# A change to a kernel

A Trainium2 kernel in raw Bass. Each change is traced through the code before it is run; then its result is given, and at the end why.

## The inputs

From the reference program:

~~~python
kernel_name = 'mk_prb_d1_jaxref_r8_1b6516'
~~~

The reference program's inputs, by name, type and shape:

~~~text
L0_attn_hidden_states: float32 [8, 256, 256]
L0_attn_W_in: float32 [256, 8512]
L0_attn_conv_w: float32 [4352, 4]
L0_attn_conv_b: float32 [4352]
L0_attn_A: float32 [64]
L0_attn_D: float32 [64]
L0_attn_dt_bias: float32 [64]
L0_attn_norm_w: float32 [4096]
L0_attn_W_out: float32 [4096, 256]
L0_ffn_W1: float32 [6, 1024, 256]
L0_ffn_B1: float32 [6, 1024]
L0_ffn_W2: float32 [6, 256, 1024]
L0_ffn_B2: float32 [6, 256]
L0_ffn_LN_G: float32 [5, 256]
L0_ffn_LN_B: float32 [5, 256]
~~~

## The kernel

This version passes the check below. Parts that the changes do not touch are left out, as marked.

~~~python
from collections import namedtuple
from contextlib import ExitStack
import concourse.bass as bass
from concourse import mybir
F32 = mybir.dt.float32
F32R = mybir.dt.float32r
ALU = mybir.AluOpType
ACT = mybir.ActivationFunctionType
P = 128
SEQ = 256
NSEQ = 8
TOK = NSEQ * SEQ
TILES = TOK // P
DM = 256
KD = DM // P
DI = 4096
NCT = DI // P
PAIRS = NCT // 2
HD = 64
HPT = P // HD
NH = DI // HD
TAPS = 4
BLK = 512
NB = TOK // BLK
TPB = BLK // P
SPB = BLK // SEQ
LW = SEQ + P
HID = 1024
KH = HID // P
NL = 6
EPS = 1e-5
TINY = 1.2e-38
CAP = 80.0
BG_BLOCK = NB - 1
HB = 4
LAG = 2
SPLITS = 3
# ... lines 38 to 46 stand in the diff
    scratch = lambda name, shape, dt=F32: nc.dram_tensor(name, shape, dt, kind="Internal").ap()
    dram = Scratch(cs=scratch("cs_rows", [NH, TOK]), xn=scratch("xn_rows", [TOK, DM]),
                   xs=scratch("xn_split", [2, P, KD, TOK]),
                   wsplit=scratch("w_split", [NCT, P, 2, 2 * KD * P]),
                   osplit=scratch("o_split", [PAIRS, P, 2, 2 * DM]),
                   decs=scratch("dec_units", [NCT, P, SPB * HPT * LW]),
                   fin=scratch("ffn_rows", [TOK, DM]))
    tiled = lambda ap: ap.rearrange("(t p) d -> p t d", p=P)
    with ExitStack() as ctx:
        def sb(name, shape, dt=F32):
            return ctx.enter_context(nc.sbuf_tensor(name, shape, dt))
        ident = sb("ident", [P, P])
        xhi = sb("xhi", [P, KD, TOK], F32R)
        xlo = sb("xlo", [P, KD, TOK], F32R)
        gmat = sb("gmat", [P, NSEQ, LW])
        tokpar = sb("tokpar", [P, TILES, NH])
# ... lines 63 to 81 stand in the diff
        sb = lambda name, shape, dt=F32: ctx.enter_context(nc.sbuf_tensor("prep_" + name, shape, dt))
        sem = lambda name: ctx.enter_context(nc.semaphore("prep_" + name))
        hid = sb("hid", [P, TILES, DM])
        stats = sb("stats", [P, TILES, 6])
        mv = sb("mv", [P, TILES, 2])
        vare = sb("vare", [P, TILES])
        rstd = sb("rstd", [P, TILES])
        mhalf = sb("mhalf", [P, TPB])
# ... lines 90 to 102 left out
        wraw = sb("wraw", [P, 2 * KD * P])
        whi = sb("whi", [P, 2 * KD, P], F32R)
        wlo = sb("wlo", [P, 2 * KD, P], F32R)
        conv = sb("conv", [P, TAPS + 1])
        w1tiles = first.raw[:, 0:KD * HID].rearrange("p (k m) -> p k m", k=KD)
# ... lines 108 to 124 left out
        hi_done = sem("hi_done")
# ... lines 126 to 135 left out
        u_done = sem("u_done")
# ... lines 137 to 151 left out
        tr_done = sem("tr_done")
        tr_copied = sem("tr_copied")
        tokpar_done = sem("tokpar_done")
        block = ctx.enter_context(nc.Block())
        @block.sync
        def _(sp):
            for b in range(NB):
                sp.dma_start(hid[:, b * TPB:(b + 1) * TPB, :],
                             tiled(hidden)[:, b * TPB:(b + 1) * TPB, :]).then_inc(hid_in[b], 16)
                if b == 0:
                    sp.dma_start(ident[:], ident_in).then_inc(const_in, 16)
                if b == 1:
                    sp.dma_start(bc_raw, w_bcdt).then_inc(bc_in, 16)
            for dst, src in ((par, dt_par), (cbc, conv_bc), (mask, mask_in)):
# ... lines 166 to 172 stand in the diff
                             hid[:, b * TPB:(b + 1) * TPB, :]).then_inc(xn_out, 16)
            sp.wait_ge(cs_done, NSEQ)
            sp.dma_start(dram.cs, dtcs[HD:P, :]).then_inc(cs_out, 16)
            sp.wait_ge(xn_out, 16 * NB)
            sp.wait_ge(cs_out, 16)
        @block.gpsimd
        def _(pool):
            pool.memset(mhalf[:], -0.5).then_inc(mhalf_set, 1)
            pool.memset(tiny[:], TINY).then_inc(tiny_set, 1)
            pool.wait_ge(mhalf_set, 1)
            for b in range(NB):
                pool.wait_ge(vare_done, b + 1)
                pool.tensor_tensor(rstd[:, b * TPB:(b + 1) * TPB], vare[:, b * TPB:(b + 1) * TPB],
                                   mhalf[:], ALU.pow).then_inc(rstd_done, 1)
                if b == 1:
                    pool.wait_ge(bc_hi_done, 1)
                    pool.tensor_tensor(bc_lo[:], bc_raw, bc_hi[:].bitcast(F32),
                                       ALU.subtract).then_inc(bc_split, 1)
            pool.wait_ge(w_hi_done, 1)
            pool.tensor_tensor(wlo[:].rearrange("p k m -> p (k m)"), wraw[:],
                               whi[:].rearrange("p k m -> p (k m)").bitcast(F32),
                               ALU.subtract).then_inc(w_lo_done, 1)
            pool.memset(ones[:], 1.0).then_inc(ones_set, 1)
            for b in range(NB):
                c = slice(b * BLK, (b + 1) * BLK)
                pool.wait_ge(ln_done, b + 1)
                pool.tensor_tensor(u[:, c], w[:, c], u[:, c], ALU.subtract).then_inc(log_done, 1)
                pool.wait_ge(log_done, b + 1)
                pool.wait_ge(v_done, b + 1)
                pool.tensor_tensor(u[:, c], v[:, c], u[:, c], ALU.add
                                   ).then_inc(softplus_done, 1)
            for j in range(KH):
                pool.wait_ge(first.hi_done, j + 1)
                hj = slice(j * P, (j + 1) * P)
                pool.tensor_tensor(first.lo[:, :, hj], w1tiles[:, :, hj],
                                   first.hi[:, :, hj].bitcast(F32),
                                   ALU.subtract).then_inc(first.split, 1)
            for b in range(NB):
                t = slice(b * TPB, (b + 1) * TPB)
                pool.wait_ge(tr_copied, b + 1)
                pool.tensor_tensor(tokpar[:, t, :], tokraw[:, t, 0:NH], tokraw[:, t, NH:],
                                   ALU.add).then_inc(tokpar_done, 1)
        @block.tensor
        def _(pe):
# ... lines 217 to 280 left out
        def _(act):
            def conv0(n):
                m, b = n // NB, n % NB
                act.wait_ge(proj_done, NB + n + 1)
                act.activation(bct[:, m, b * BLK:(b + 1) * BLK], bank[(NB + n) % 8][:], ACT.Identity,
                               bias=cbc[:, m, TAPS:TAPS + 1],
                               scale=cbc[:, m, TAPS - 1:TAPS]).then_inc(conv0_done, 1)
            for b in range(NB):
                if b == 1:
                    act.wait_ge(bc_in, 16)
                    act.copy(bc_hi[:], bc_raw).then_inc(bc_hi_done, 1)
                for k in range(KD):
                    act.wait_ge(xt_done, KD * b + k + 1)
# ... lines 294 to 300 stand in the diff
                c = slice(b * BLK, (b + 1) * BLK)
                act.wait_ge(proj_done, b + 1)
                act.activation(u[:, c], bank[b][:], ACT.Abs, bias=par[:, 0:1]).then_inc(abs_done, 1)
                act.activation(v[:, c], bank[b][:], ACT.Relu, bias=par[:, 0:1]).then_inc(v_done, 1)
                for j in (2 * b, 2 * b + 1):
                    hj = slice(j * P, (j + 1) * P)
                    act.copy(first.hi[:, :, hj], w1tiles[:, :, hj]).then_inc(first.hi_done, 1)
# ... lines 308 to 331 left out
            for b in range(NB):
                c = slice(b * BLK, (b + 1) * BLK)
                act.wait_ge(softplus_done, b + 1)
                act.activation(dtcs[0:HD, c], u[0:HD, c], ACT.Ln,
                               bias=tiny[0:HD, :]).then_inc(logdt_done, 1)
# ... lines 337 to 351 left out
        def _(dve):
# ... lines 353 to 439 left out
def project(pe, dst, w_hi, w_lo, xhi, xlo, b):
    cols = slice(b * BLK, (b + 1) * BLK)
# ... lines 442 to 445 left out
def load_rows(sp, cs_dram, srow, srow_in, c, b):
    for h in range(HPT):
        sp.dma_start(srow[:, b, h, :],
                     cs_dram[HPT * c + h:HPT * c + h + 1, b * BLK:(b + 1) * BLK]
                     .partition_broadcast(P)).then_inc(srow_in[b], 16)
def conv_tap(dve, dst, src, weight, k):
    d = dst.rearrange("p (s t) -> p s t", t=SEQ)
    s = src.rearrange("p (s t) -> p s t", t=SEQ)
    return dve.scalar_tensor_tensor(d[:, :, k:SEQ], s[:, :, 0:SEQ - k], weight, d[:, :, k:SEQ],
                                    ALU.mult, ALU.add)
def wait_past(eng, sem, count):
# ... lines 457 to 494 stand in the diff
        srow_in = [sem(f"srow_in{i}") for i in range(NB - 1)]
# ... lines 496 to 505 left out
        floor_set = sem("floor_set")
# ... lines 507 to 517 left out
        o_added = sem("o_added")
# ... lines 519 to 537 stand in the diff
                sp.dma_start(wlo[:, e].rearrange("p k m -> p (k m)").bitcast(F32), dram.wsplit[c][:, 1]).then_inc(w_in[e], 16)
            def load_o(q):
                e = q % 2
                sp.dma_start(ohi[:, e].rearrange("p e d -> p (e d)").bitcast(F32), dram.osplit[q][:, 0]).then_inc(o_in[e], 16)
                sp.dma_start(olo[:, e].rearrange("p e d -> p (e d)").bitcast(F32), dram.osplit[q][:, 1]).then_inc(o_in[e], 16)
# ... lines 543 to 557 stand in the diff
                if c + 1 < NCT:
                    for b in range(COMPUTED):
                        sp.wait_ge(dec_done, SPB * (COMPUTED * c + b + 1))
                        load_rows(sp, dram.cs, srow, srow_in, c + 1, b)
                        if b == 1 and 1 <= c < NCT - 2:
                            sp.wait_ge(conv_done, NB * (c + 1))
                            sp.dma_start(conv[:, c % 2], conv_par[c + 2]).then_inc(conv_in[c % 2], 16)
                            sp.wait_ge(pz_done, NB * (c + 1))
                            load_w(c + 2)
# ... lines 567 to 572 stand in the diff
                if c % 2 and c >= 5:
# ... lines 574 to 576 left out
            sp.dma_start(fin, tiled(dram.fin)).then_inc(fin_in, 16)
            for b in range(NB):
                sp.wait_ge(out_rows, TPB * (b + 1))
# ... lines 580 to 587 stand in the diff
                if not 0 <= c < NCT:
# ... lines 589 to 591 left out
                pool.tensor_tensor(glo[:, t.par, cols(b)], yg[:, b, :],
# ... lines 593 to 609 left out
            def step(c):
# ... lines 611 to 624 left out
            steps(step)
            pool.wait_ge(pool_set, 2)
            for half in range(2):
# ... lines 628 to 639 stand in the diff
                    pe.wait_ge(conv_done, NB * t.c + b - 1)
                else:
                    wait_past(pe, z_done, NB * t.c + b - 1)
                project(pe, pa[b % 2], whi[:, t.par, 0:KD], wlo[:, t.par, 0:KD], xhi, xlo,
# ... lines 644 to 665 left out
            def outputs(c, b, s):
# ... lines 667 to 678 left out
                for j, i, m in ((0, slice(o, o + SEQ), slice(0, SEQ)),
                                (1, slice(o + P, o + SEQ), slice(SEQ, LW))):
                    for h in range(HPT):
                        hp = slice(h * HD, (h + 1) * HD)
                        last = pe.matmul(py[b % 2][hp, i], xtok[:, b % 2, 2 * s + j, hp],
                                         ring(c, b)[:, s, h, m], start=(j == 0), stop=(j == 1))
                last.then_inc(y_done, 1)
            def output_rows(c, k):
# ... lines 687 to 692 stand in the diff
                wait_past(pe, o_added, 2 * NB * q + 2 * b + i - 1)
                for t in (2 * i, 2 * i + 1):
                    dst = po[i][:, (t % 2) * DM:(t % 2 + 1) * DM]
                    r = slice((b * TPB + t) * P, (b * TPB + t + 1) * P)
# ... lines 697 to 712 left out
            def step(c):
# ... lines 714 to 737 left out
                output_rows(c - 1, 0)
# ... lines 739 to 747 stand in the diff
                t = tile_of(c)
# ... lines 749 to 753 left out
                act.activation(xt[t.par][:, cols(b)], pa[b % 2], ACT.Identity,
                               bias=conv[:, t.par, TAPS:TAPS + 1],
                               scale=conv[:, t.par, TAPS - 1:TAPS]).then_inc(conv0_done, 1)
# ... lines 757 to 770 left out
            def decays(c, b, s):
# ... lines 772 to 782 left out
                for h in range(HPT):
                    act.activation(ring(c, b)[:, s, h, P:SEQ], srow[:, b, h, i1:i1 + P], ACT.Exp,
                                   bias=tokpar[:, tile, HPT * c + h:HPT * c + h + 1], scale=-1.0)
                d = ring(c, b)[:, s].rearrange("p h (k i) -> p h k i", i=P)[:, :, 0:3:2, :]
                act.activation(d, d, ACT.Exp, scale=-1.0).then_inc(dec_done, 1)
            def square(c, b):
# ... lines 789 to 793 left out
                if c == 0:
                    act.activation(sqacc[:, cols(b)], yg[:, b, :], ACT.Square).then_inc(sq_done, 1)
# ... lines 796 to 798 left out
            def copy_tokens(c, b):
                if not 0 <= c < NCT:
# ... lines 801 to 806 stand in the diff
                         ).then_inc(xtok_copied, 1)
            def high(c, b):
# ... lines 809 to 813 left out
                act.copy(ghi[:, t.par, cols(b)], yg[:, b, :]).then_inc(ghi_done, 1)
            def step(c):
# ... lines 816 to 842 left out
                silu_x(c + 1, 1)
# ... lines 844 to 851 stand in the diff
                t = tile_of(c)
                before, done = [(conv0_done, tap1_done), (tap1_done, tap2_done),
                                (tap2_done, conv_done)][k - 1]
# ... lines 855 to 862 stand in the diff
                t = tile_of(c)
                i0 = s * SEQ
                if s == 0:
                    dve.wait_ge(srow_in[b], 16 * HPT * (t.c + 1))
                wait_past(dve, y_done, SPB * (NB * (t.c - 1) + b) + s + 1)
                for h in range(HPT):
                    first = SEQ if s == 0 else P
                    for j, i, k in ((0, slice(i0, i0 + first), slice(0, first)),
                                    (1, slice(i0 + P, i0 + SEQ), slice(SEQ, LW))):
# ... lines 872 to 898 left out
            def add_rows(c, k):
# ... lines 900 to 902 left out
                m = 2 * NB * q + 2 * b + i
# ... lines 904 to 909 stand in the diff
                    dve.tensor_tensor(rows, po[i][:], rows, ALU.add).then_inc(o_added, 1)
            def mean_squares(half):
                t = slice(half * TILES // 2, (half + 1) * TILES // 2)
                dve.wait_ge(ms_done, half + 1)
                dve.tensor_scalar(meansq[:, t], pt[:, t], 1.0 / DI, EPS, ALU.mult,
                                  ALU.add).then_inc(ms_copied, 1)
# ... lines 916 to 922 left out
            def step(c):
# ... lines 924 to 952 left out
                taps(c + 2, 1, 3)
# ... lines 954 to 987 stand in the diff
        p3 = ps("p3")
        floor = ps("floor")
        rows2 = [p2[t // 2][:, t % 2 * DM:(t % 2 + 1) * DM] for t in range(TPB)]
# ... lines 991 to 997 stand in the diff
        w2_split = sem("w2_split")
        grow_in = sem("grow_in")
        brow_done = sem("brow_done")
        first_done = sem("first_done")
        gelu_done = sem("gelu_done")
# ... lines 1003 to 1025 stand in the diff
        oraw_in = sem("bg_oraw_in")
        scaled_o = sem("bg_scaled_o")
        bhi_done = sem("bg_hi_done")
        blo_done = sem("bg_lo_done")
        split_out = [sem(f"bg_split_out{i}") for i in range(SPLITS)]
        bg_arg_done = sem("bg_arg_done")
# ... lines 1032 to 1041 stand in the diff
            n, j = max(m, 0) // KH, m % KH
            i = table.get((n % NB, j)) if m >= 0 else None
# ... lines 1044 to 1054 left out
        def before(l, b):
            if b == 0:
                return (l - 1, NB - 1) if l else None
            return (l, b - 1) if l < NL - 1 else None
# ... lines 1059 to 1066 stand in the diff
                             ).then_inc(split_out[n % SPLITS], 16)
                sp.dma_start(shape(dst[:, 1]), low.bitcast(F32)).then_inc(split_out[n % SPLITS], 16)
            def stored(n):
                sp.wait_ge(split_out[n % SPLITS], 32 * (n // SPLITS + 1))
            def load_w(c):
                sp.dma_start(wraw[:, c % SPLITS], w_xz[c]).then_inc(wraw_in[c % SPLITS], 16)
            def load_o(q):
                sp.dma_start(oraw[:], w_out[q]).then_inc(oraw_in, 16)
# ... lines 1075 to 1081 left out
            sp.dma_start(grow[:, 2, :], b2[0:1, :].partition_broadcast(P)).then_inc(grow_in, 16)
            sp.dma_start(res[:], tiled(dram.xn)).then_inc(res_in, 16)
            load_srow(1)
            sp.dma_start(gbc[:], ln_cols).then_inc(const_in, 16)
# ... lines 1086 to 1088 left out
            load_o(0)
# ... lines 1090 to 1096 stand in the diff
                                             b2[l + 1:l + 2, :])):
                        sp.dma_start(grow[:, i, :], row.partition_broadcast(P)).then_inc(grow_in, 16)
                    sp.dma_start(w2raw[:], w2[l + 1]).then_inc(w2_in, 16)
                if l == 0 and j == 3:
                    cols = slice(b * BLK, (b + 1) * BLK)
# ... lines 1102 to 1130 left out
                for s in range(SPB):
                    for k in units(m, s + 3):
                        sp.wait_ge(bg_g_done, SPB * k + s + 1)
                        sp.dma_start(dram.decs[k][:, s * HPT * LW:(s + 1) * HPT * LW],
                                     unit[:, k % 2, s].rearrange("p h i -> p (h i)")
                                     ).then_inc(unit_out[k % 2][s], 16)
            slots(step)
            for s in range(SPB):
                sp.wait_ge(unit_out[0][s], 8 * NCT)
# ... lines 1140 to 1158 stand in the diff
                pool.tensor_tensor(w1lo[:, :, hj], w1tiles[:, :, hj], w1hi[:, :, hj].bitcast(F32),
                                   ALU.subtract).then_inc(w1_split, 1)
            def w2_lo(l, j):
                pool.wait_ge(w2_hi_done, KH * l + j + 1)
# ... lines 1163 to 1194 left out
            def step(m, l, b, j):
# ... lines 1196 to 1219 left out
                if l == NL - 1 and (b, j) in HIDDEN_SLOTS:
                    i = HIDDEN_SLOTS.index((b, j))
                    r = res[:, i * TPB:(i + 1) * TPB, :]
                    pool.wait_ge(hid_in[i % 2], 16 * (i // 2 + 1))
# ... lines 1224 to 1231 stand in the diff
                    pe.wait_ge(w1_split, KH * l + j + 1)
                if j == 0 and l:
                    pe.wait_ge(xlo_done, KD * (n - NB + 1))
                wait_past(pe, hlo_done, KH * n + j - HB + 1)
                hj = slice(j * P, (j + 1) * P)
                project(pe, p1[j % HB][:], w1hi[:, :, hj], w1lo[:, :, hj], xhi, xlo,
                        b).then_inc(first_done, 1)
            def transposes(l, b, k):
                n = NB * l + b
                if k == 0:
                    pe.wait_ge(norm_done, TPB * (n + 1))
                wait_past(pe, xlo_done, KD * n + k)
                for t in range(TPB):
                    last = pe.transpose(p3[:, t * P:(t + 1) * P],
                                        u[:, b % 2, t, k * P:(k + 1) * P], ident[:])
                last.then_inc(tr_done, 1)
            def second_product(l, b, j):
                n = NB * l + b
                if b == 0:
                    pe.wait_ge(w2_split, KH * l + j + 1)
                pe.wait_ge(hlo_done, KH * n + j + 1)
                for t in range(TPB):
                    if j == 0 and t % 2 == 0:
                        wait_past(pe, u_done, TPB * (n - 1) + t + 2)
                    dst = rows2[t]
                    k = slice(t * P, (t + 1) * P)
                    pe.matmul(dst, hhi[:, j, k], w2hi[:, j, :], start=(j == 0 and t % 2 == 0), stop=False)
                    pe.matmul(dst, hhi[:, j, k], w2lo[:, j, :], start=False, stop=False)
# ... lines 1260 to 1268 stand in the diff
                elif l < NL - 1:
# ... lines 1270 to 1278 stand in the diff
                act.wait_ge(first_done, m + 1)
                act.activation(p1[j % HB][:], p1[j % HB][:], ACT.Gelu,
                               bias=b1c[:, j:j + 1]).then_inc(gelu_done, 1)
                act.wait_ge(gelu_done, m + 1)
                wait_past(act, second_done, m - KH + 1)
                act.copy(hhi[:, j, :], p1[j % HB][:]).then_inc(hhi_done, 1)
            def x_hi(l, b, k):
# ... lines 1286 to 1289 left out
                act.copy(xhi[:, k, b * BLK:(b + 1) * BLK], p3[:]).then_inc(xhi_done, 1)
            def w1_hi(l, j):
                hj = slice(j * P, (j + 1) * P)
                act.copy(w1hi[:, :, hj], w1tiles[:, :, hj]).then_inc(w1_hi_done, 1)
# ... lines 1294 to 1300 stand in the diff
                act.wait_ge(wraw_in[k % SPLITS], 16 * ((k - 1) // SPLITS + 1))
                wait_past(act, split_out[n % SPLITS], 32 * (n // SPLITS))
                act.copy(bhi[:, n % SPLITS], wraw[:, k % SPLITS]).then_inc(bhi_done, 1)
            def split_o(k):
                n, q = splits(k), k // 2
                act.wait_ge(oraw_in, 16 * (q + 1))
                for e in range(2):
                    act.activation(oraw[:, e, 0:DM], oraw[:, e, 0:DM], ACT.Identity,
                                   scale=oraw[:, e, DM:DM + 1]).then_inc(scaled_o, 1)
# ... lines 1310 to 1313 left out
            def decays(k):
                act.wait_ge(bg_arg_done, SPB * (k + 1))
# ... lines 1316 to 1319 left out
            for j in range(KH):
                hidden_tile(0, 0, j)
                w2_hi(0, j)
# ... lines 1323 to 1329 stand in the diff
                    biases(l + 1)
                if b < NB - 1:
# ... lines 1332 to 1336 left out
                if b == 3 and not last:
                    act.wait_ge(second_done, KH * (NB * l + b) + j + 1)
# ... lines 1339 to 1345 left out
                    if k % 2:
                        split_o(k)
# ... lines 1348 to 1355 stand in the diff
                dve.tensor_tensor(hlo[:, j, :], p1[j % HB][:], hhi[:, j, :].bitcast(F32),
                                  ALU.subtract).then_inc(hlo_done, 1)
            def sums(l, b):
                n = NB * l + b
                dve.wait_ge(res_done, n + 1)
                if n >= 2:
                    dve.wait_ge(tr_done, KD * (n - 1))
                    dve.wait_ge(res_done, NB + n - 1)
# ... lines 1364 to 1383 left out
            def x_full(l, b, k):
# ... lines 1385 to 1387 left out
                dve.wait_ge(tr_done, KD * n + k + 1)
                col = 2 * KD * l + k
                dve.tensor_scalar(p3[:], p3[:], gbc[:, col:col + 1],
                                  gbc[:, col + KD:col + KD + 1], ALU.mult,
                                  ALU.add).then_inc(xf_done, 1)
            def x_lo(l, b, k):
                n = NB * l + b
                dve.wait_ge(xhi_done, KD * n + k + 1)
# ... lines 1396 to 1408 stand in the diff
                wait_past(dve, unit_out[k % 2][s], 16 * (k // 2))
                for hd in range(HPT):
                    i0 = s * SEQ
                    for jt, i, seg in ((0, slice(i0, i0 + SEQ), slice(0, SEQ)),
                                       (1, slice(i0 + P, i0 + SEQ), slice(SEQ, LW))):
# ... lines 1414 to 1420 left out
            dve.memset(floor[:, 0:1], -CAP).then_inc(floor_set, 1)
            dve.wait_ge(floor_set, 1)
            for j in range(KH - LAG):
                h_lo(j)
            def step(m, l, b, j):
                last = l == NL - 1
                prior = before(l, b)
                if j == 0:
# ... lines 1429 to 1435 stand in the diff
                    x_lo(*older(l, b), 1)
                if prior and j == 1:
                    normalised(*prior)
                if m + KH - LAG < NL * NB * KH:
# ... lines 1440 to 1444 left out
                for s in range(SPB):
# ... lines 1446 to 1452 stand in the diff
    from concourse.bass_utils import run_bass_kernel_spmd
    a = {k: np.asarray(v) for k, v in inputs.items()}
    def cols(x, n):
# ... lines 1456 to 1459 left out
    conv = np.concatenate([a["L0_attn_conv_w"], a["L0_attn_conv_b"][:, None]], axis=1)
    conv = conv.reshape(NCT + 2, P, TAPS + 1)
    w1 = a["L0_ffn_W1"].transpose(0, 2, 1).reshape(NL, KD, P, HID).transpose(0, 2, 1, 3)
# ... lines 1463 to 1465 left out
    ln_cols = np.stack([a["L0_ffn_LN_G"].reshape(NL - 1, KD, P), a["L0_ffn_LN_B"].reshape(NL - 1, KD, P)],
                       axis=1)
    arrays = dict(
        hidden=a["L0_attn_hidden_states"].reshape(TOK, DM),
        w_bcdt=np.concatenate([dt, dt, bc], axis=2),
        w_xz=xz.transpose(2, 0, 1, 3).reshape(NCT, P, 2 * KD * P),
        conv_par=conv[:NCT],
        d_par=np.repeat(a["L0_attn_D"], HD).reshape(NCT, P, 1),
        conv_bc=np.moveaxis(conv[NCT:], 0, 1),
        dt_par=np.stack([np.tile(a["L0_attn_dt_bias"], 2), np.tile(a["L0_attn_A"], 2)], axis=1),
        w_out=np.concatenate([a["L0_attn_W_out"], a["L0_attn_norm_w"][:, None]], axis=1)
        .reshape(NCT // 2, 2, P, DM + 1).transpose(0, 2, 1, 3),
        w1=np.concatenate([w1.reshape(NL, P, KD * HID), b1], axis=2),
        w2=a["L0_ffn_W2"].transpose(0, 2, 1).reshape(NL, KH, P, DM).transpose(0, 2, 1, 3),
        b2=a["L0_ffn_B2"],
        ln_g=a["L0_ffn_LN_G"],
        ln_b=a["L0_ffn_LN_B"],
        ln_cols=np.moveaxis(ln_cols, 3, 0).reshape(P, -1),
# ... lines 1484 to 1495 left out
~~~

## The check

Each version is built for the chip and then run in the instruction-level simulator with its race detector on. The run must end, and the outputs must be finite and agree with the reference within bounds. A version can fail by a data race, a semaphore race, a deadlock, NaN or inf, wrong values, a read of memory that it has not written, or a refusal by the build. The simulator fills memory that was never written with NaN and refuses most reads of bytes that still belong to an earlier tile.

## Change 1, to the kernel above

~~~diff
--- before.py
+++ after.py
@@ -38,9 +38,13 @@
 WEIGHT_SLOTS = {(0, 2): 0, (0, 6): 1, (1, 2): 2, (1, 6): 3, (2, 2): 4, (3, 2): 5}
 UNIT_SLOTS = {(0, 2): 0, (0, 4): 1, (1, 2): 2, (1, 4): 3, (2, 3): 4, (3, 3): 5}
 TILES_PER_LAYER = 6
+SLOTS = NL * NB * KH
 HIDDEN_SLOTS = [(0, 3), (0, 5), (1, 1), (1, 4)]
 Scratch = namedtuple("Scratch", "cs xn xs wsplit osplit decs fin")
-W1 = namedtuple("W1", "raw hi lo loaded hi_done split")
+W1 = namedtuple("W1", "raw hi lo bias loaded hi_done split")
+Handover = namedtuple("Handover", "rows_read rows_stored x_back scaled transposed hidden_added res_done units_stored")
+Programs = namedtuple("Programs", "sync gpsimd tensor scalar vector last_rows back rows_out")
+Small = namedtuple("Small", "meansq mhalf rms onesq")
 Stages = namedtuple("Stages", "px_done pz_done conv0_done tap1_done tap2_done conv_done x_done z_done")
 def build(nc, hidden, w_bcdt, conv_bc, dt_par, w_xz, conv_par, d_par, w_out,
           w1, w2, b2, ln_g, ln_b, ln_cols, ident_in, mask_in, out):
@@ -63,19 +67,49 @@
         xt0 = sb("xt0", [P, TOK])
         zt0 = sb("zt0", [P, TOK])
         stages = Stages(*[ctx.enter_context(nc.semaphore(name)) for name in Stages._fields])
+        conv = sb("mix_conv", [P, 2, TAPS + 1])
+        dcol = sb("mix_dcol", [P, 2, 1])
+        small = Small(meansq=sb("mix_meansq", [P, TILES]), mhalf=sb("mix_mhalf", [P, TILES]),
+                      rms=sb("mix_rms", [P, TILES]), onesq=sb("mix_onesq", [P, 2]))
+        b1raw = sb("b1raw", [P, KH])
+        sem = lambda name: ctx.enter_context(nc.semaphore(name))
         with ExitStack() as early:
-            w1raw = early.enter_context(nc.sbuf_tensor("w1raw", [P, KD * HID + KH], F32))
+            w1raw = early.enter_context(nc.sbuf_tensor("w1raw", [P, KD * HID], F32))
             w1hi = early.enter_context(nc.sbuf_tensor("w1hi", [P, KD, HID], F32R))
             w1lo = early.enter_context(nc.sbuf_tensor("w1lo", [P, KD, HID], F32R))
-            w1_in = early.enter_context(nc.semaphore("w1_in"))
-            w1_hi_done = early.enter_context(nc.semaphore("w1_hi_done"))
-            w1_split = early.enter_context(nc.semaphore("w1_split"))
-            first = W1(w1raw, w1hi, w1lo, w1_in, w1_hi_done, w1_split)
+            first = W1(w1raw, w1hi, w1lo, b1raw, sem("w1_in"), sem("w1_hi_done"), sem("w1_split"))
             prepare(nc, hidden, dram, w_bcdt, conv_bc, dt_par, mask_in, ident_in, ident,
                     xhi, xlo, gmat, tokpar, w_xz, conv_par, xt0, zt0, stages, w1, first, tiled)
-            mlp(nc, hidden, dram, w1, w2, b2, ln_g, ln_b, ln_cols, w_xz, w_out, ident, xhi, xlo,
-                gmat, tokpar, first, tiled)
-        mix(nc, dram, conv_par, d_par, ident, xhi, xlo, gmat, tokpar, xt0, zt0, stages, out, tiled)
+            handover = Handover(*[sem(f"handover_{name}") for name in Handover._fields])
+            feed = mlp(nc, ctx, hidden, dram, w1, w2, b2, ln_g, ln_b, ln_cols, w_xz, w_out, ident, xhi, xlo,
+                       gmat, tokpar, first, tiled, handover)
+        mixer = mix(nc, ctx, dram, conv_par, d_par, ident, xhi, xlo, gmat, tokpar, xt0, zt0, stages, out, tiled,
+                    conv, dcol, small, handover, feed)
+        block = ctx.enter_context(nc.Block())
+        @block.sync
+        def _(sp):
+            feed.sync(sp)
+            mixer.sync(sp)
+        @block.gpsimd
+        def _(pool):
+            feed.gpsimd(pool)
+            mixer.gpsimd(pool)
+        @block.tensor
+        def _(pe):
+            feed.tensor(pe, 0, SLOTS - 2)
+            mixer.tensor(pe, -2, 2)
+            feed.tensor(pe, SLOTS - 2, SLOTS)
+            mixer.tensor(pe, 2, NCT + 5)
+        @block.scalar
+        def _(act):
+            feed.scalar(act)
+            mixer.scalar(act)
+        @block.vector
+        def _(dve):
+            feed.vector(dve)
+            mixer.vector(dve, -2, 0)
+            feed.last_rows(dve)
+            mixer.vector(dve, 0, NCT + 5)
 def prepare(nc, hidden, dram, w_bcdt, conv_bc, dt_par, mask_in, ident_in, ident,
             xhi, xlo, gmat, tokpar, w_xz, conv_par, xt0, zt0, stages, w1, first, tiled):
     with ExitStack() as ctx:
@@ -166,7 +200,8 @@
                 sp.dma_start(dst[:], src).then_inc(consts_in, 16)
             sp.dma_start(wraw[:], w_xz[0]).then_inc(w_in, 16)
             sp.dma_start(conv[:], conv_par[0]).then_inc(conv_in, 16)
-            sp.dma_start(first.raw[:], w1[0]).then_inc(first.loaded, 16)
+            sp.dma_start(first.raw[:], w1[0][:, 0:KD * HID]).then_inc(first.loaded, 16)
+            sp.dma_start(first.bias[:], w1[0][:, KD * HID:]).then_inc(first.loaded, 16)
             for b in range(NB):
                 sp.wait_ge(xn_done, TPB * (b + 1))
                 sp.dma_start(tiled(dram.xn)[:, b * TPB:(b + 1) * TPB, :],
@@ -294,7 +329,7 @@
                     act.copy(xhi[:, k, b * BLK:(b + 1) * BLK], tp[b % 2][k][:]).then_inc(hi_done, 1)
             act.wait_ge(w_in, 16)
             act.copy(whi[:].rearrange("p k m -> p (k m)"), wraw[:]).then_inc(w_hi_done, 1)
-            act.wait_ge(first.loaded, 16)
+            act.wait_ge(first.loaded, 32)
             act.wait_ge(consts_in, 48)
             act.wait_ge(tiny_set, 1)
             for b in range(NB):
@@ -457,38 +492,35 @@
     if not (isinstance(count, int) and count <= 0):
         eng.wait_ge(sem, count)
 Tile = namedtuple('Tile', 'c par pair')
-def mix(nc, dram, conv_par, d_par, ident, xhi, xlo, gmat, tokpar, xt0, zt0, stages, out, tiled):
-    with ExitStack() as ctx:
+def mix(nc, outer, dram, conv_par, d_par, ident, xhi, xlo, gmat, tokpar, xt0, zt0, stages, out, tiled,
+        conv, dcol, small, handover, feed):
+    ctx = outer
+    if True:
         sb = lambda name, shape, dt=F32: ctx.enter_context(nc.sbuf_tensor("mix_" + name, shape, dt))
         ps = lambda name: ctx.enter_context(nc.psum_tensor("mix_" + name, [P, BLK], F32))
-        sem = lambda name: ctx.enter_context(nc.semaphore("mix_" + name))
-        dcol = sb("dcol", [P, 2, 1])
+        sem = lambda name: outer.enter_context(nc.semaphore("mix_" + name))
+        meansq, mhalf, rms, onesq = small
         whi = sb("whi", [P, 2, 2 * KD, P], F32R)
         wlo = sb("wlo", [P, 2, 2 * KD, P], F32R)
-        conv = sb("conv", [P, 2, TAPS + 1])
-        srow = sb("srow", [P, NB - 1, HPT, BLK])
         xt = [xt0, sb("xt1", [P, TOK])]
         zt = [zt0, sb("zt1", [P, TOK])]
         acc = sb("acc", [P, TILES, DM])
-        meansq = sb("meansq", [P, TILES])
-        mhalf = sb("mhalf", [P, TILES])
-        rms = sb("rms", [P, TILES])
         ohi = sb("ohi", [P, 2, 2, DM], F32R)
         olo = sb("olo", [P, 2, 2, DM], F32R)
-        xtok = sb("xtok", [P, 2, TPB, P])
-        dec = sb("dec", [P, NB, SPB, HPT, LW])
         yg = sb("yg", [P, NB, BLK])
+        sqacc = sb("sqacc", [P, TOK])
         ghi = sb("ghi", [P, 2, TOK], F32R)
         glo = sb("glo", [P, 2, TOK], F32R)
+        srow = sb("srow", [P, NB - 1, HPT, BLK])
+        dec = sb("dec", [P, NB, SPB, HPT, LW])
+        xtok = sb("xtok", [P, 2, TPB, P])
         sq = sb("sq", [P, 2, BLK])
-        sqacc = sb("sqacc", [P, TOK])
-        onesq = sb("onesq", [P, 2])
         pab = ctx.enter_context(nc.psum_tensor("mix_pab", [P, 2 * BLK], F32))
         pa = [pab[:, i * BLK:(i + 1) * BLK] for i in range(2)]
+        py = [ps(f"py{i}") for i in range(2)]
+        po = [ps(f"po{i}") for i in range(2)]
         pt = ps("pt")
         floor = ps("floor")
-        py = [ps(f"py{i}") for i in range(2)]
-        po = [ps(f"po{i}") for i in range(2)]
         fin = xhi[:].bitcast(F32).rearrange("p k t -> p (k t)").rearrange("p (t d) -> p t d", t=TILES)
         w_in = [sem(f"w_in{i}") for i in range(2)]
         conv_in = [sem(f"conv_in{i}") for i in range(2)]
@@ -519,19 +551,17 @@
         pool_set = sem("pool_set")
         ms_done = sem("ms_done")
         ms_copied = sem("ms_copied")
-        block = ctx.enter_context(nc.Block())
         def tile_of(c):
             return Tile(c, c % 2, c // 2)
         COMPUTED = NB - 1
         def ring(c, b):
             return dec[:, b]
-        def steps(step):
-            for c in range(-2, NCT + 5):
+        def steps(step, start=-2, stop=NCT + 5):
+            for c in range(start, stop):
                 step(c)
         def cols(b):
             return slice(b * BLK, (b + 1) * BLK)
-        @block.sync
-        def _(sp):
+        def sync(sp):
             def load_w(c):
                 e = c % 2
                 sp.dma_start(whi[:, e].rearrange("p k m -> p (k m)").bitcast(F32), dram.wsplit[c][:, 0]).then_inc(w_in[e], 16)
@@ -543,15 +573,25 @@
             def load_units(c):
                 sp.dma_start(dec[:, BG_BLOCK].rearrange("p s h i -> p (s h i)"), dram.decs[c]
                              ).then_inc(units_in, 16)
-            load_rows(sp, dram.cs, srow, srow_in, 0, 0)
             load_w(1)
             sp.dma_start(conv[:, 1], conv_par[1]).then_inc(conv_in[1], 16)
             sp.dma_start(dcol[:, 0], d_par[0]).then_inc(d_in[0], 16)
-            load_rows(sp, dram.cs, srow, srow_in, 0, 1)
-            load_rows(sp, dram.cs, srow, srow_in, 0, 2)
-            load_units(0)
+            for b in range(COMPUTED):
+                load_rows(sp, dram.cs, srow, srow_in, 0, b)
             load_w(2)
             sp.dma_start(conv[:, 0], conv_par[2]).then_inc(conv_in[0], 16)
+            feed.back(sp, 0)
+            feed.back(sp, 1)
+            sp.wait_ge(handover.scaled, NB * (NL - 1))
+            sp.wait_ge(handover.res_done, NB * NL)
+            sp.wait_ge(handover.transposed, KD * NB * (NL - 1))
+            load_units(0)
+            feed.rows_out(sp, 0)
+            feed.back(sp, 2)
+            feed.rows_out(sp, 1)
+            feed.back(sp, 3)
+            feed.rows_out(sp, 2)
+            sp.wait_ge(handover.hidden_added, NB)
             load_o(0)
             load_o(1)
             for c in range(NCT):
@@ -567,6 +607,8 @@
                 if c:
                     sp.wait_ge(y_done, SPB * NB * c)
                     load_units(c)
+                if c == 0:
+                    feed.rows_out(sp, NB - 1)
                 if c + 1 < NCT:
                     wait_past(sp, yd_done, NB * c)
                     sp.dma_start(dcol[:, (c + 1) % 2], d_par[c + 1]).then_inc(d_in[(c + 1) % 2], 16)
@@ -580,8 +622,7 @@
                 sp.dma_start(tiled(out)[:, b * TPB:(b + 1) * TPB, :],
                              acc[:, b * TPB:(b + 1) * TPB, :]).then_inc(out_done, 16)
             sp.wait_ge(out_done, 16 * NB)
-        @block.gpsimd
-        def _(pool):
+        def gpsimd(pool):
             pool.memset(onesq[:], 1.0).then_inc(pool_set, 1)
             pool.memset(mhalf[:], -0.5).then_inc(pool_set, 1)
             def low(c, b):
@@ -628,12 +669,13 @@
                 t = slice(half * TILES // 2, (half + 1) * TILES // 2)
                 pool.wait_ge(ms_copied, half + 1)
                 pool.tensor_tensor(rms[:, t], meansq[:, t], mhalf[:, t], ALU.pow).then_inc(rms_done, 1)
-        @block.tensor
-        def _(pe):
+        def tensor(pe, start, stop):
             def project_x(c, b):
                 if not 1 <= c < NCT:
                     return
                 t = tile_of(c)
+                if c == 1 and b == 0:
+                    pe.wait_ge(handover.x_back, 32 * NB)
                 if b == 0:
                     pe.wait_ge(w_in[t.par], 32 * ((t.c + 1) // 2))
                 if b >= 2:
@@ -687,6 +729,8 @@
                 if not 2 <= c < NCT + 2:
                     return
                 q, b, i = c // 2 - 1, 2 * (c % 2) + k // 2, k % 2
+                if q == 0 and b == 0:
+                    pe.wait_ge(handover.rows_read, TPB * NB * NL)
                 if i == 0:
                     pe.wait_ge(glo_done, NB * (2 * q + 1) + b + 1)
                     pe.wait_ge(o_in[q % 2], 32 * (q // 2 + 1))
@@ -739,9 +783,8 @@
                 output_rows(c - 1, 1)
                 if c - 1 == NCT + 1:
                     mean_squares(1)
-            steps(step)
-        @block.scalar
-        def _(act):
+            steps(step, start, stop)
+        def scalar(act):
             def conv0(c, b):
                 if not 1 <= c < NCT:
                     return
@@ -801,6 +844,8 @@
                     return
                 t = tile_of(c)
                 n = NB * t.c + b
+                if n == 0:
+                    act.wait_ge(handover.res_done, NB * NL)
                 act.wait_ge(xtok_done, n + 1)
                 wait_past(act, y_done, SPB * (n - 1))
                 act.copy(xtok[:, b % 2].rearrange("p t c -> p (t c)"), pt[:]
@@ -844,8 +889,7 @@
                 silu_z(c + 1, 2)
                 silu_x(c + 1, 2)
             steps(step)
-        @block.vector
-        def _(dve):
+        def vector(dve, start, stop):
             def taps(c, i, k):
                 if not 1 <= c < NCT:
                     return
@@ -855,8 +899,12 @@
                 dve.wait_ge(before, NB * c + 2 * i + 2)
                 conv_tap(dve, xt[t.par][:, 2 * i * BLK:2 * (i + 1) * BLK], pab[:],
                          conv[:, t.par, TAPS - 1 - k:TAPS - k], k).then_inc(done, 2)
-            dve.memset(floor[:, 0:1], -CAP).then_inc(floor_set, 1)
-            dve.wait_ge(floor_set, 1)
+            if start < 0:
+                dve.wait_ge(handover.units_stored, 1)
+                dve.wait_ge(handover.res_done, NB * NL)
+                dve.wait_ge(handover.transposed, KD * NB * (NL - 1))
+                dve.memset(floor[:, 0:1], -CAP).then_inc(floor_set, 1)
+                dve.wait_ge(floor_set, 1)
             def exponents(c, b, s):
                 if not 0 <= c < NCT:
                     return
@@ -904,6 +952,8 @@
                 dve.wait_ge(o_done, m + 1)
                 wait_past(dve, o_added, m - 2 * NB + 1)
                 rows = acc[:, b * TPB + 2 * i:b * TPB + 2 * i + 2, :].rearrange("p t d -> p (t d)")
+                if m == 0:
+                    dve.wait_ge(handover.rows_stored, 16 * NB)
                 if q == 0:
                     dve.tensor_copy(rows, po[i][:]).then_inc(o_added, 1)
                 else:
@@ -954,34 +1004,35 @@
                 add_dx(c + 1, 1)
                 gate(c + 1, 1)
                 exponents(c + 2, 0, 1)
-            steps(step)
-def mlp(nc, hidden, dram, w1, w2, b2, ln_g, ln_b, ln_cols, w_xz, w_out, ident, xhi, xlo,
-        gmat, tokpar, first, tiled):
+            steps(step, start, stop)
+        return Programs(sync, gpsimd, tensor, scalar, vector, None, None, None)
+def mlp(nc, outer, hidden, dram, w1, w2, b2, ln_g, ln_b, ln_cols, w_xz, w_out, ident, xhi, xlo,
+        gmat, tokpar, first, tiled, handover):
     with ExitStack() as ctx:
         sb = lambda name, shape, dt=F32: ctx.enter_context(nc.sbuf_tensor("mlp_" + name, shape, dt))
         ps = lambda name: ctx.enter_context(nc.psum_tensor("mlp_" + name, [P, BLK], F32))
-        sem = lambda name: ctx.enter_context(nc.semaphore("mlp_" + name))
-        w1raw, w1hi, w1lo, w1_in, w1_hi_done, w1_split = first
+        sem = lambda name: outer.enter_context(nc.semaphore("mlp_" + name))
+        w1raw, w1hi, w1lo, b1raw, w1_in, w1_hi_done, w1_split = first
         res = sb("res", [P, TILES, DM])
         w2raw = sb("w2raw", [P, KH, DM])
         w2hi = sb("w2hi", [P, KH, DM], F32R)
         w2lo = sb("w2lo", [P, KH, DM], F32R)
+        hhi = sb("hhi", [P, KH, BLK], F32R)
+        hlo = sb("hlo", [P, KH, BLK], F32R)
+        unit = sb("unit", [P, 2, SPB, HPT, LW])
+        srow = sb("srow", [P, 2, HPT, BLK])
+        wraw = sb("wraw", [P, SPLITS, 2 * KD * P])
+        bhi = sb("bhi", [P, SPLITS, 2 * KD * P], F32R)
+        u = sb("u2", [P, 2, TPB, DM])
+        grow = sb("grow", [P, 3, DM])
+        oraw = sb("oraw", [P, 2, DM + 1])
         b1c = sb("b1c", [P, KH])
         gbc = sb("gbc", [P, (NL - 1) * 2 * KD])
-        grow = sb("grow", [P, 3, DM])
-        hhi = sb("hhi", [P, KH, BLK], F32R)
-        hlo = sb("hlo", [P, KH, BLK], F32R)
-        u = sb("u2", [P, 2, TPB, DM])
         stats = sb("stats2", [P, TPB, 6])
         mv = sb("mv2", [P, TPB, 2])
         vare = sb("vare2", [P, TPB])
         rstd = sb("rstd2", [P, TPB])
         mhalf = sb("mhalf2", [P, TPB])
-        srow = sb("srow", [P, 2, HPT, BLK])
-        unit = sb("unit", [P, 2, SPB, HPT, LW])
-        wraw = sb("wraw", [P, SPLITS, 2 * KD * P])
-        oraw = sb("oraw", [P, 2, DM + 1])
-        bhi = sb("bhi", [P, SPLITS, 2 * KD * P], F32R)
         hidt = [w2raw[:, i * TPB:(i + 1) * TPB, :] for i in range(2)]
         p1 = [ps(f"p1{i}") for i in range(HB)]
         p2 = [ps(f"p2{i}") for i in range(2)]
@@ -991,7 +1042,7 @@
         const_in = sem("const_in2")
         res_in = sem("res_in")
         x_saved = [sem(f"x_saved{b}") for b in range(NB)]
-        x_back = sem("x_back")
+        x_back = handover.x_back
         w2_in = sem("w2_in")
         b1_done = sem("b1_done")
         w2_hi_done = sem("w2_hi_done")
@@ -1003,23 +1054,23 @@
         hhi_done = sem("hhi_done")
         hlo_done = sem("hlo_done")
         second_done = sem("second_done")
-        u_done = sem("u_done2")
+        u_done = handover.rows_read
         stats_done = sem("stats_done2")
         stats_seen = sem("stats_seen")
         mv_done = sem("mv_done2")
         vare_done = sem("vare_done2")
         rstd_done = sem("rstd_done2")
         norm_done = sem("norm_done2")
-        tr_done = sem("tr_done2")
+        tr_done = handover.transposed
         xf_done = sem("xf_done")
         xhi_done = sem("xhi_done")
         xlo_done = sem("xlo_done")
-        scaled_done = sem("scaled_done")
-        res_done = sem("res_done")
+        scaled_done = handover.scaled
+        res_done = handover.res_done
         pool_set = sem("pool_set2")
         hid_in = [sem(f"hid_in2{i}") for i in range(2)]
-        all_added = sem("all_added")
-        fin_out = sem("fin_out")
+        all_added = handover.hidden_added
+        fin_out = handover.rows_stored
         floor_set = sem("floor_set2")
         srow_in = [sem(f"bg_srow_in{i}") for i in range(2)]
         wraw_in = [sem(f"bg_wraw_in{i}") for i in range(SPLITS)]
@@ -1032,10 +1083,9 @@
         bg_dec_done = sem("bg_dec_done")
         bg_g_done = sem("bg_g_done")
         unit_out = [[sem(f"bg_unit_out{e}{i}") for i in range(SPB)] for e in range(2)]
-        block = ctx.enter_context(nc.Block())
-        w1tiles = w1raw[:, 0:KD * HID].rearrange("p (k m) -> p k m", k=KD)
-        def slots(step):
-            for m in range(NL * NB * KH):
+        w1tiles = w1raw[:].rearrange("p (k m) -> p k m", k=KD)
+        def slots(step, start=0, stop=SLOTS):
+            for m in range(start, stop):
                 n, j = m // KH, m % KH
                 step(m, n // NB, n % NB, j)
         def at(table, m):
@@ -1059,8 +1109,7 @@
         def older(l, b):
             n = NB * l + b - 2
             return divmod(n, NB) if 0 <= n < NB * (NL - 1) else None
-        @block.sync
-        def _(sp):
+        def sync(sp):
             def store_split(n, dst, low, shape):
                 sp.wait_ge(blo_done, n + 1)
                 sp.dma_start(shape(dst[:, 0]), shape(bhi[:, n % SPLITS].bitcast(F32))
@@ -1090,7 +1139,9 @@
             def step(m, l, b, j):
                 if l < NL - 1 and b == 0 and j == 0:
                     sp.wait_ge(w2_split, KH * l + KH)
-                    sp.dma_start(w1raw[:], w1[l + 1]).then_inc(w1_in, 16)
+                    sp.dma_start(w1raw[:], w1[l + 1][:, 0:KD * HID]).then_inc(w1_in, 16)
+                    sp.wait_ge(b1_done, l + 1)
+                    sp.dma_start(b1raw[:], w1[l + 1][:, KD * HID:]).then_inc(w1_in, 16)
                 if l < NL - 1 and b == 0 and j == 2:
                     sp.wait_ge(res_done, NB * (l + 1))
                     for i, row in enumerate((ln_g[l:l + 1, :], ln_b[l:l + 1, :],
@@ -1140,19 +1191,18 @@
                 sp.wait_ge(unit_out[1][s], 8 * NCT)
             for i in range(SPLITS):
                 sp.wait_ge(split_out[i], 32 * ((NCT - 1 + PAIRS + SPLITS - 1 - i) // SPLITS))
-            for b in range(NB):
-                cols = slice(b * BLK, (b + 1) * BLK)
-                sp.wait_ge(first_done, KH * (NB * (NL - 1) + b + 1))
-                for i, half in enumerate((xhi, xlo)):
-                    sp.dma_start(half[:, :, cols].bitcast(F32), dram.xs[i][:, :, cols]).then_inc(x_back, 16)
-            for b in range(NB):
-                sp.wait_ge(u_done, TPB * (NB * (NL - 1) + b + 1))
-                sp.dma_start(tiled(dram.fin)[:, b * TPB:(b + 1) * TPB, :],
-                             res[:, b * TPB:(b + 1) * TPB, :]).then_inc(fin_out, 16)
-            sp.wait_ge(x_back, 32 * NB)
-            sp.wait_ge(fin_out, 16 * NB)
-        @block.gpsimd
-        def _(pool):
+            sp.wait_ge(w1_split, KH * NL)
+            sp.sem_inc(handover.units_stored, 1)
+        def back(sp, b):
+            cols = slice(b * BLK, (b + 1) * BLK)
+            sp.wait_ge(first_done, KH * (NB * (NL - 1) + b + 1))
+            for i, half in enumerate((xhi, xlo)):
+                sp.dma_start(half[:, :, cols].bitcast(F32), dram.xs[i][:, :, cols]).then_inc(x_back, 16)
+        def rows_out(sp, b):
+            sp.wait_ge(u_done, TPB * (NB * (NL - 1) + b + 1))
+            sp.dma_start(tiled(dram.fin)[:, b * TPB:(b + 1) * TPB, :],
+                         res[:, b * TPB:(b + 1) * TPB, :]).then_inc(fin_out, 16)
+        def gpsimd(pool):
             def w1_lo(l, j):
                 pool.wait_ge(w1_hi_done, KH * l + j + 1)
                 hj = slice(j * P, (j + 1) * P)
@@ -1224,8 +1274,7 @@
                     pool.wait_ge(res_done, NB * NL)
                     pool.tensor_tensor(r, r, hidt[i % 2], ALU.add).then_inc(all_added, 1)
             slots(step)
-        @block.tensor
-        def _(pe):
+        def tensor(pe, start, stop):
             def first_product(l, b, j):
                 n = NB * l + b
                 if b == 0 and l:
@@ -1260,9 +1309,10 @@
                     last = pe.matmul(dst, hlo[:, j, k], w2hi[:, j, :], start=False,
                                      stop=(j == KH - 1 and t % 2 == 1))
                 last.then_inc(second_done, 1)
-            for j in range(KH):
-                first_product(0, 0, j)
             def step(m, l, b, j):
+                if m == 0:
+                    for i in range(KH):
+                        first_product(0, 0, i)
                 second_product(l, b, j)
                 if b < NB - 1:
                     first_product(l, b + 1, j)
@@ -1270,9 +1320,8 @@
                     first_product(l + 1, 0, j)
                 if j in (2, 5) and before(l, b):
                     transposes(*before(l, b), (j - 2) // 3)
-            slots(step)
-        @block.scalar
-        def _(act):
+            slots(step, start, stop)
+        def scalar(act):
             def hidden_tile(l, b, j):
                 n = NB * l + b
                 m = KH * n + j
@@ -1294,7 +1343,7 @@
             def w2_hi(l, j):
                 act.copy(w2hi[:, j, :], w2raw[:, j, :]).then_inc(w2_hi_done, 1)
             def biases(l):
-                act.copy(b1c[:], w1raw[:, KD * HID:]).then_inc(b1_done, 1)
+                act.copy(b1c[:], b1raw[:]).then_inc(b1_done, 1)
                 act.wait_ge(b1_done, l + 1)
             def split_w(k):
                 n = splits(k) - 1
@@ -1323,7 +1372,7 @@
             def step(m, l, b, j):
                 last = l == NL - 1
                 if j == 0 and b == 2 and not last:
-                    act.wait_ge(w1_in, 16 * (l + 2))
+                    act.wait_ge(w1_in, 32 * (l + 2))
                 if j == 0 and b == 3 and not last:
                     act.wait_ge(w2_in, 16 * (l + 2))
                     act.wait_ge(gelu_done, KH * NB * (l + 1))
@@ -1348,8 +1397,14 @@
                 for k in units(m, 1):
                     decays(k)
             slots(step)
-        @block.vector
-        def _(dve):
+        def last_sums(dve, b):
+            n = NB * (NL - 1) + b
+            dve.wait_ge(all_added, b + 1)
+            dve.wait_ge(second_done, KH * (n + 1))
+            for t in range(TPB):
+                r = res[:, b * TPB + t, :]
+                dve.tensor_tensor(r, rows2[t], r, ALU.add).then_inc(u_done, 1)
+        def vector(dve):
             def h_lo(m):
                 j = m % KH
                 dve.wait_ge(hhi_done, m + 1)
@@ -1396,13 +1451,6 @@
                 dve.tensor_tensor(xlo[:, k, b * BLK:(b + 1) * BLK], p3[:],
                                   xhi[:, k, b * BLK:(b + 1) * BLK].bitcast(F32),
                                   ALU.subtract).then_inc(xlo_done, 1)
-            def last_sums(b):
-                n = NB * (NL - 1) + b
-                dve.wait_ge(all_added, b + 1)
-                dve.wait_ge(second_done, KH * (n + 1))
-                for t in range(TPB):
-                    r = res[:, b * TPB + t, :]
-                    dve.tensor_tensor(r, rows2[t], r, ALU.add).then_inc(u_done, 1)
             def exponents(k, s):
                 if s == 0:
                     dve.wait_ge(srow_in[k % 2], 16 * HPT * (k // 2 + 1))
@@ -1429,7 +1477,7 @@
                     if prior:
                         sums(*prior)
                     elif last:
-                        last_sums(b - 1)
+                        last_sums(dve, b - 1)
                 if prior and j == 0:
                     variances(*prior)
                 if older(l, b) and j == 0:
@@ -1446,7 +1494,9 @@
                     for k in units(m, 0):
                         exponents(k, s)
             slots(step)
-            last_sums(NB - 1)
+        def last_rows(dve):
+            last_sums(dve, NB - 1)
+        return Programs(sync, gpsimd, tensor, scalar, vector, last_rows, back, rows_out)
 def kernel(**inputs):
     import numpy as np
     import concourse.bacc as bacc
~~~

### Trace

1. Hunks in diff order.
- `build`: `SLOTS` = 192 and new tuples. `conv`, `dcol`, four small mixer tiles and `b1raw` become persistent. `prepare` stays alone, while `mlp` and `mix` return programs run in one Block.
- `prepare`: the `w1[0]` load splits into `raw` and `bias`, and `first.loaded` goes 16 to 32.
- `mix` head: tiles and PSUM reordered, semaphores on `outer`.
- mixer SP: interleaves `feed.back` and `feed.rows_out`, with handover waits.
- mixer PE, ACT, DVE: waits on `x_back`, `rows_read`, `res_done`, `rows_stored`, `units_stored`, `transposed`.
- `mlp`: tiles reordered, eight semaphores aliased to handover, Block removed, SP tail replaced, `w1_in` 32 per layer, `last_sums` hoisted.

2. Python shapes. `W1` has seven fields, and `mlp` unpacks seven in that order. `Small` unpacks as meansq, mhalf, rms, onesq. `Programs` gets eight values from both functions. Closed.

3. SBUF total. Persistent: ident 512, xhi and xlo 32768, gmat 12288, tokpar 4096, xt0 and zt0 16384, giving 66048; small tiles and b1raw add 280. MLP: w1 24576, res 16384, w2 tiles 24576, hhi and hlo 32768, unit 12288, srow 8192, wraw and bhi 12288, u 8192, grow 3072, oraw 2056, small 288, giving 144680. The sum is 211008, against about 208 KiB. Padding of about fifteen small tiles to 32 bytes stays under that. The mixer overlay ends at 143360, which is less. `prepare` grows by under 400 bytes, and its total cannot be formed.

4. The overlay, as offsets after the persistent tiles, given the stack release the earlier version already used:
- whi, wlo 0–8192 on w1raw; xt1 on w1hi; zt1 on w1lo.
- acc 24576–40960 exactly on res; ohi, olo on w2raw.
- yg 49152–57344 on w2hi; sqacc on w2lo; ghi on hhi; glo on hlo.
- mixer srow 98304–110592 inside unit (98304–110592).
- dec 110592–135168 on mlp srow, wraw, bhi and half 0 of u; xtok on half 1 of u; sq on grow and oraw.
PSUM: pab on p1[0..1], py on p1[2..3], po on p2, pt on p3, floor on floor. Each pair needs an order, because the Block barrier is gone.

5. First SP loads. `load_w(1)` overwrites w1raw. Its last readers are `w1_hi` and `w1_lo`; `sp.wait_ge(w1_split, KH * NL)` is 48, and counts are 8 from `prepare` plus 8 for each of five layers. It closes. `load_rows` overwrites unit: SP has waited `unit_out` at 8*NCT for each slot, being 16 half-sets of 16. The wsplit source is stored by the `split_out` waits.

6. `load_units(0)` writes dec block 3, 129024–135168, on bhi and u[:,0]. bhi is released by `split_out`. u is read by transposes (`transposed` >= 2*4*5 = 40) and by the scaling that feeds `res_done` >= 24. Both waits precede the load.

7. DVE `exponents` writes dec blocks 0–2 over mlp srow, wraw and bhi. It waits `units_stored`, raised by `sp.sem_inc` only after SP has waited on the DMAs. That is a sequencer increment, but the DMAs were already confirmed by their own semaphores, so the warning about a trailing nop in the Trainium skill's page "PSUM — Partial Sum Buffer" does not bite.

8. Banks at the PE switch. PE runs feed slots 0–189, mixer steps -2..1, then slots 190 and 191. Slot 189 (j=5) waited `hlo_done` 190, so p1[0] and p1[1] are free for pab. p1[2] and p1[3] still hold j=6 and 7. Can `outputs(0,0)` overwrite py[0]? Its dec operand comes from DVE exponents queued behind every `h_lo`, and VectorE is strict FIFO by the Trainium skill's TensorE page. Closed. p3: `first_product(5,3,0)` waited `xlo_done` 40, the last reader.

9. Slots 190 and 191 still read hhi, hlo, w2hi, w2lo at j=6,7 and write p2.
- w2hi j=6,7 is 55296–57344, exactly yg block 3; w2lo likewise is sqacc block 3.
- hhi j=6,7 is 77824–81920, which is ghi parity 1, blocks 2 and 3, so it belongs to c=1.
Is yg[:,3] written before them? The last gate of DVE step c is `gate(c + 1, 1)`, so the last gate of step -1 is gate(0,1), with blocks 2 and 3 apparently left to step 0. Step 0 follows `last_rows`, which waits `second_done` 192. The ordering closes if the omitted lines keep that pattern.
- po is first used by `output_rows(2,0)` at PE step 3, behind `rows_read` 96 = 4*4*6.

10. Is there a cycle? `last_rows` on DVE waits for slots 190 and 191, which come after PE mixer step 1. DVE `taps(c + 2, 1, 3)` puts taps(1) in step -1 and taps(2) in step 0. `project_x(2, 2)` waits `conv_done` 9, so it must not sit in PE step 0 or 1. The PE step's calls are left out. `output_rows(c - 1, 0)` reads glo of 2q+1 at PE step 2q+3, while the gate runs in DVE step 2q. ghi has two parities, so the next use, 2q+2, gated from DVE step 2q+1, needs that PE step. This fits PE numbering about two ahead of DVE, so PE step 1 is the start of project_x(1), matched by the first taps(1) in DVE step -1. The split at 2 and 0 is then consistent, but it is inferred.

11. The other waits around that split. `hidden_tile` 191 waits `second_done` 184, and PE has raised 190. `last_sums(2)` waits 184. SP `back(3)` waits `first_done` 192, reached at slot (5,2,7). `rows_out(2)` uses last_sums(2), inside feed.vector. `rows_out(3)` stands after the loads for c=1, so exponents(1,0) in DVE step -1 gets its rows; dcol for c=1 is needed only in step 0. No cycle in printed lines.

12. x return. PE waits `x_back` 128 before project_x(1,0); SP issues all four pairs (8*16 = 128) before any wait on mixer work. xhi block b is overwritten only after its `first_done`. xt1 and zt1 are written behind PE projections, after PE waited `w1_split` 48.

13. res and acc. DVE waits `rows_stored` 64 before the first acc write, and four stores of 16 give 64. ohi and olo follow `hidden_added` 4, after the last hidt reads. xtok at n=0 waits `res_done` 24 and `xtok_done`, behind all PE transposes.

14. Bias split. `first.loaded` 32 is both DMAs in full. For layer l+1 the `b1raw` load waits `b1_done` l+1, after the copy of layer l; ACT waits `w1_in` 32*(l+2), the total of both. Closed, with no deadlock: b1_done of layer l precedes layer l.

15. Forecast. The riskiest access is yg block 3 and ghi over operands of the last two MLP slots; `dve.wait_ge(second_done, KH * (n + 1))` in `last_rows` orders it. The residual risk is a deadlock at the PE split, whose step lines are omitted; the evidence favours a matching offset. A pass is expected.

Verdict before the run: it passes the check (chance of passing: 77 in 100).

### Result

The version passed the check.

## Why change 1 passed

A near version read memory that it had not written, or went out of bounds:

~~~text
RuntimeError: Attempt to read data for psum tensor mix_floor (id: 23) accessed memory that's potentially conflicting with
  - mlp_floor (line 1011, 
~~~

From that version to this one:

~~~diff
--- before.py
+++ after.py
@@ -900,4 +900,10 @@
                 conv_tap(dve, xt[t.par][:, 2 * i * BLK:2 * (i + 1) * BLK], pab[:],
                          conv[:, t.par, TAPS - 1 - k:TAPS - k], k).then_inc(done, 2)
+            if start < 0:
+                dve.wait_ge(handover.units_stored, 1)
+                dve.wait_ge(handover.res_done, NB * NL)
+                dve.wait_ge(handover.transposed, KD * NB * (NL - 1))
+                dve.memset(floor[:, 0:1], -CAP).then_inc(floor_set, 1)
+                dve.wait_ge(floor_set, 1)
             def exponents(c, b, s):
                 if not 0 <= c < NCT:
@@ -905,8 +911,4 @@
                 t = tile_of(c)
                 i0 = s * SEQ
-                if c == 0 and b == 0 and s == 0:
-                    dve.wait_ge(handover.units_stored, 1)
-                    dve.wait_ge(handover.res_done, NB * NL)
-                    dve.wait_ge(handover.transposed, KD * NB * (NL - 1))
                 if s == 0:
                     dve.wait_ge(srow_in[b], 16 * HPT * (t.c + 1))
~~~

The easiest place to break was the floor bank. Before the change the MLP and the mixer each had their own Block and wrote their own `floor`. Now the mixer's DVE program runs in two calls, `mixer.vector(dve, -2, 0)` and `mixer.vector(dve, 0, NCT + 5)`.

The line that keeps it right is `dve.memset(floor[:, 0:1], -CAP).then_inc(floor_set, 1)`, followed by `dve.wait_ge(floor_set, 1)`. Both stand under `if start < 0:`, so they run once, before the first mixer step.

The near version had the three handover waits inside `exponents` and no such memset in the printed difference. Its message names a read of `mix_floor` in memory still credited to `mlp_floor`. Both tensors fall in the eighth bank: `p1`, `p2`, `p3` and `pab`, `py`, `po`, `pt` each fill seven before it. The MLP had put `-CAP` in the same column, so the bytes were likely right on a chip (not run). The rule that decides the near case is the checker's: bytes must be written under the new tensor's name.

The moved waits cannot close a cycle on printed lines. `units_stored` is raised at the end of the feed's SP program, and `res_done` and `transposed` reach 24 and 40 within the feed. Among the waits that order the other overlays are `rows_read` 96, `rows_stored` 64, `x_back` 128, `second_done` 192, `w1_split` 48 and `hidden_added` 4.

The trace in hindsight. The forecast was right. Steps 4 to 13, with the overlay and its waits, carried it, but none reached the near version's fault: step 4 says only "floor on floor" and never asks who writes `mix_floor` before `exponents` reads it.

One count in step 1 is false. Step 1: "eight semaphores aliased to handover". Seven existing ones are aliased (`x_back`, `u_done`, `tr_done`, `scaled_done`, `res_done`, `all_added`, `fin_out`); `units_stored` is new. The byte sums and counts of the other steps recount correctly.

Steps 9 and 10 rested on left-out step bodies for `gate` and `project_x`. The pass settles the doubt about a deadlock at the PE split, and about the order of `yg` block 3, for the simulator only.

To carry over. When two phases are merged into one block over shared PSUM or SBUF addresses, check for each tensor of the later phase, constants included, that a write under its own name precedes its first read, even where the old bytes hold the same value.
